# A change to a kernel

A Trainium2 kernel in Tile. Each change is traced through the code before it is run; then its result is given, and at the end why.

## The inputs

From the reference program:

~~~python
kernel_name = 'mk_adj_preln_d2_adj_512_f156f6'
def setup_inputs(seed: int = 0):
    np.random.seed(seed)
    _w = jnp.asarray
    def _rec_inputs():
        import jax
        import jax.numpy as jnp
        _gk = jax.random.key(seed)
        x = -0.0001117 + 0.9999 * jax.random.normal(jax.random.fold_in(_gk, 1), (64, 256, 512), jnp.float32)
        _w = (1.0 + jnp.arange(256, dtype=jnp.float32)) ** -0.5
        _w = _w / _w.mean()
        _pij = jnp.clip(0.0625 * _w[:, None] * _w[None, :], 0.0, 1.0)
        _a = jax.random.uniform(jax.random.fold_in(_gk, 2), (256, 256)) < _pij
        adj = _a.astype(jnp.int32)
        return x, adj
    x, adj = _rec_inputs()
    def _L0_gnn_setup():
        import jax, jax.numpy as jnp
        import numpy as np
        B, N, F, F1 = (1024, 75, 512, 256)
        NEG = -1000000000.0
        ALPHA = 0.2
        key = jax.random.key(seed)
        k1, k2, k3, k4 = jax.random.split(key, 4)
        X = jax.random.normal(k1, (B, N, F), dtype=jnp.float32)
        A = jax.random.randint(k2, (N, N), 0, 2, dtype=jnp.int32)
        W = jax.random.normal(k3, (F, F1), dtype=jnp.float32) * (1.0 / np.sqrt(F))
        a = jax.random.normal(k4, (2, F1, 1), dtype=jnp.float32) * (1.0 / np.sqrt(F1))
        return {'X': X, 'A': A, 'W': W, 'a': a}
    _L0_gnn_all = _L0_gnn_setup()
    _L0_gnn_in = {k: v for k, v in _L0_gnn_all.items() if k in ('W', 'a', )}
    del _L0_gnn_all
    def _L1_gnn_setup():
        import jax, jax.numpy as jnp
        import numpy as np
        D_MODEL = 512
        NUM_HEADS = 8
        D_HEAD = D_MODEL // NUM_HEADS
        B, N = (4, 2048)
        key = jax.random.key(seed)
        ks = jax.random.split(key, 10)
        s = 1.0 / np.sqrt(D_MODEL)
        inp = {'h': jax.random.normal(ks[0], (B, N, D_MODEL), dtype=jnp.float32), 'adj': jax.random.randint(ks[1], (N, N), 0, 2, dtype=jnp.int32), 'Wq': jax.random.uniform(ks[2], (D_MODEL, D_MODEL), jnp.float32, -s, s), 'bq': jax.random.uniform(ks[3], (D_MODEL,), jnp.float32, -s, s), 'Wk': jax.random.uniform(ks[4], (D_MODEL, D_MODEL), jnp.float32, -s, s), 'bk': jax.random.uniform(ks[5], (D_MODEL,), jnp.float32, -s, s), 'Wv': jax.random.uniform(ks[6], (D_MODEL, D_MODEL), jnp.float32, -s, s), 'bv': jax.random.uniform(ks[7], (D_MODEL,), jnp.float32, -s, s), 'Wo': jax.random.uniform(ks[8], (D_MODEL, D_MODEL), jnp.float32, -s, s), 'bo': jax.random.uniform(ks[9], (D_MODEL,), jnp.float32, -s, s)}
        return inp
    _L1_gnn_all = _L1_gnn_setup()
    _L1_gnn_in = {k: v for k, v in _L1_gnn_all.items() if k in ('Wq', 'bq', 'Wk', 'bk', 'Wv', 'bv', 'Wo', 'bo', )}
    del _L1_gnn_all
    return {
        "x": x,
        "adj": adj,
        "L0_gnn_W": _L0_gnn_in["W"],
        "L0_gnn_a": _L0_gnn_in["a"],
        "L1_gnn_Wq": _L1_gnn_in["Wq"],
        "L1_gnn_bq": _L1_gnn_in["bq"],
        "L1_gnn_Wk": _L1_gnn_in["Wk"],
        "L1_gnn_bk": _L1_gnn_in["bk"],
        "L1_gnn_Wv": _L1_gnn_in["Wv"],
        "L1_gnn_bv": _L1_gnn_in["bv"],
        "L1_gnn_Wo": _L1_gnn_in["Wo"],
        "L1_gnn_bo": _L1_gnn_in["bo"],
    }
~~~

## The kernel

This version passes the check below. Parts that the changes do not touch are left out, as marked.

~~~python
from contextlib import ExitStack
import concourse.bass as bass
import concourse.tile as tile
from concourse import mybir
from concourse.masks import make_identity
from concourse._compat import with_exitstack
F32 = mybir.dt.float32
I32 = mybir.dt.int32
AF = mybir.ActivationFunctionType
ALU = mybir.AluOpType
AX = mybir.AxisListType
P = 128
EPS = 1e-5
ALPHA = 0.2
NEG = -1000000000.0
MASKED = -1e30
LARGEST_SCORE = 64.0
LARGEST_VALUE = 1e6
class Remembers:
    def __init__(self, engine):
        self.engine, self.last = engine, None
    def __getattr__(self, operation):
        def call(*args, **kwargs):
            instruction = getattr(self.engine, operation)(*args, **kwargs)
            self.last = instruction.ins.name
            return instruction
        return call
def two_gnn_layers(tc, *args):
    nc = tc.nc
    with tc.tile_pool(name="verdict", bufs=1) as pool:
        wrong = pool.tile([1, 1], I32, name="wrong")
        bounded(tc, *args, wrong)
        again = nc.values_load(wrong[0:1, 0:1], min_val=0, max_val=1)
        with tc.If(again > 0):
            tc.strict_bb_all_engine_barrier()
            any_inputs(tc, *args)
# ... lines 37 to 54 left out
):
    nc = tc.nc
    vector, scalar, gpsimd = (Remembers(e) for e in (nc.vector, nc.scalar, nc.gpsimd))
    B, N, D = x.shape
    F1 = w0.shape[1]
    DH = 64
    HP = D // P
    NT = N // P
    GB = 2
    GT = GB * NT
    TOK = GB * N
    NG = B // GB
    QH = 4
    NQ = D // DH // QH
    S = 32
    scale = 1.0 / DH**0.5
    const = ctx.enter_context(tc.tile_pool(name="const", bufs=1))
    big = ctx.enter_context(tc.tile_pool(name="big", bufs=2))
    att = ctx.enter_context(tc.tile_pool(name="att", bufs=2))
    small = ctx.enter_context(tc.tile_pool(name="small", bufs=6))
    psum = ctx.enter_context(tc.tile_pool(name="psum", bufs=1, space=bass.MemoryType.PSUM))
    dram = ctx.enter_context(tc.tile_pool(name="dram", bufs=2, space=bass.MemoryType.DRAM))
    def mm(name):
        return psum.tile([P, 512], F32, tag="turn", name=name, bufs=5)
    def held_bank(n, name):
        return psum.tile([P, 512], F32, tag=f"held{n}", name=name, bufs=1)
    def after(instruction, name):
        tc.add_manual_dep(
            instruction.ins, name,
            mybir.DependencyInfo(mybir.DependencyClass.NoSync, mybir.DependencyReason.DATA),
            reason="the engine's order",
        )
    def not_sooner(engine, operation, *args, **kwargs):
        last = engine.last
        after(getattr(engine, operation)(*args, **kwargs), last)
    before = []
    def in_order(instruction):
        if before:
            after(instruction, before.pop())
        before.append(instruction.ins.name)
    def matmul(*args, **kwargs):
        in_order(nc.tensor.matmul(*args, **kwargs))
    def transpose(*args):
        in_order(nc.tensor.transpose(*args))
    xg = x.rearrange("(g b) (t p) d -> g b p t d", b=GB, p=P)
    og = out.rearrange("(g b) (t p) d -> g b p t d", b=GB, p=P)
    xs = {}
    def load(g, b):
        xs[g, b] = big.tile([P, NT, D], F32, tag="x", name=f"x{g}_{b}", bufs=7)
        nc.sync.dma_start(xs[g, b], xg[g, b])
    load(0, 0)
    load(0, 1)
    ident = const.tile([P, P], F32, name="ident")
    make_identity(nc, ident)
    w0_sb = const.tile([P, HP, F1 + 2], F32, name="w0_sb")
    nc.sync.dma_start(w0_sb[:, :, 2:], w0.rearrange("(c p) o -> p c o", p=P))
    maskT = const.tile([P, NT, N], F32, name="maskT")
    bad = const.tile([P, 2, NT], F32, name="bad")
    adj_i = att.tile([P, NT, N], I32, tag="e", name="adj_i")
    nc.sync.dma_start(adj_i, adj.rearrange("(t p) k -> p t k", p=P))
    a_b = att.tile([P, 2, F1], F32, tag="xn", name="a_b")
# ... lines 116 to 118 left out
    prod = att.tile([P, F1], F32, tag="r", name="prod", bufs=1)
    for c in range(HP):
        for s in range(2):
            vector.scalar_tensor_tensor(
                prod, w0_sb[:, c, 2:], 1.0, a_b[:, s, :], op0=ALU.mult, op1=ALU.mult,
                accum_out=w0_sb[:, c, s : s + 1],
            )
    edge = att.tile([P, NT, N], F32, tag="e", name="edge")
    vector.tensor_scalar(edge, adj_i, 0.0, None, op0=ALU.not_equal)
    pt = mm("pt_mask").rearrange("p (k q) -> p k q", k=NT)
    for kb in range(NT):
        for t in range(NT):
# ... lines 131 to 138 left out
    for g in (1, 2):
        for b in range(GB):
            load(g, b)
    W11, W12, W21, W22, T2, T3, T4 = range(7)
    T1 = W12
    w_sb = {}
    for name, src in (("q", wqT), ("k", wkT), ("v", wvT)):
        w_sb[name] = const.tile([P, 2, 7, D // 2], F32, name=f"w{name}_sb")
# ... lines 147 to 151 left out
    w_sb["o"] = const.tile([P, 2, 7, D // 2], F32, name="wo_sb")
    bv_col = const.tile([P, 2, 2], F32, name="bv_col")
    rows = woT.rearrange("(q j h d) o -> j h d q o", j=QH, h=2, d=S)
    bv_rows = bv.rearrange("(q j h d) -> j h d q", j=QH, h=2, d=S)
    for j in range(QH):
        for half in range(2):
            nc.sync.dma_start(w_sb["o"][j * S : (j + 1) * S, half, :4, :], rows[j, half])
            nc.sync.dma_start(bv_col[j * S : (j + 1) * S, half, :], bv_rows[j, half])
    bcol = {}
    for name, src in (("q", bq), ("k", bk)):
        bcol[name] = const.tile([P, HP], F32, name=f"b{name}_sb")
        nc.sync.dma_start(bcol[name], src.rearrange("(c p) -> p c", p=P))
    b_out = const.tile([P, D], F32, name="b_out")
# ... lines 165 to 167 left out
    rexp = const.tile([P, NT], F32, name="rexp")
    gpsimd.memset(rexp, -0.5)
    ones = const.tile([P, P], F32, name="ones")
    gpsimd.memset(ones, 1.0)
    def weight_sums(name):
        w = w_sb[name]
        not_sooner(vector, "tensor_sub", w[:, :, T3, :], w[:, :, W22, :], w[:, :, W12, :])
        vector.tensor_sub(w[:, :, T1, :], w[:, :, W12, :], w[:, :, W11, :])
        vector.tensor_sub(w[:, :, T2, :], w[:, :, W22, :], w[:, :, T1, :])
        vector.tensor_sub(w[:, :, T4, :], w[:, :, W21, :], w[:, :, T2, :])
    def last_bias():
        pb = mm("pb")
        b = att.tile([P, 2, 2, P], F32, tag="kept", name="bv_wide")
        for q in range(NQ):
            for half in range(2):
                gpsimd.tensor_scalar(
                    b[:, half, q, :], ones, bv_col[:, half, q : q + 1], None, op0=ALU.mult
                )
                matmul(
                    pb, b[:, half, q, :], w_sb["o"][:, half, 2 * q : 2 * q + 2, :],
                    start=(q == 0 and half == 0), stop=(q == NQ - 1 and half == 1),
                )
        vector.tensor_add(b_out, pb, b_out)
    def judge():
        part = const.tile([P, 10], F32, name="part")
        vector.memset(part, 0.0)
        room = att.tile([P, 2 * HP + 1, P], F32, tag="p", name="room", bufs=1)
        heads = room[:, 2 * HP, :]
# ... lines 196 to 199 left out
        def bank(name):
            return mm(name).rearrange("p (h o) -> p h o", h=HP)
        for n, name in enumerate(("q", "k")):
            gram = bank(f"gram_{name}")
            for hp in range(HP):
# ... lines 205 to 209 left out
            vector.tensor_mul(
                power[name], gram, heads[:, None, :].to_broadcast([P, HP, P])
            )
            yield
        for i in range(3):
            for n, name in enumerate(("q", "k")):
                square = bank(f"square_{name}{i}")
                for hp in range(HP):
                    a = power[name][:, hp, :]
                    matmul(square[:, hp, :], a, a, start=True, stop=True)
                if i < 2:
                    vector.tensor_copy(power[name], square)
                else:
                    scalar.activation(
                        power[name], square, AF.Square, accum_out=part[:, 8 + n : 9 + n]
                    )
                yield
        def squares(col, *srcs):
            sums = small.tile([P, HP], F32, tag="sums", name=f"sums{col}", bufs=2)
            for i, src in enumerate(srcs):
                to = mm(f"squares{col}_{i}")[:, : src.free_size()]
                if len(src.shape) == 3:
                    to = to.rearrange("p (a b) -> p a b", a=src.shape[1])
                scalar.activation(to, src, AF.Square, accum_out=sums[:, i : i + 1])
            vector.reduce_sum(part[:, col : col + 1], sums[:, : len(srcs)], axis=AX.X)
        squares(3, *[w_sb["v"][:, :, i, :] for i in range(HP)])
        yield
        for i in range(2):
            squares(i, w0_sb[:, :, i])
        squares(2, *[w0_sb[:, c, 2:] for c in range(HP)])
        squares(4, bcol["q"])
        squares(5, bcol["k"])
        squares(6, bv_col)
        vector.reduce_max(part[:, 7:8], bad.rearrange("p a t -> p (a t)"), axis=AX.X)
        yield
        total = mm("total")[:, :10]
        matmul(total, ones, part, start=True, stop=True)
        norm = const.tile([P, 10], F32, name="norm")
        vector.tensor_scalar(norm, total, 1e-30, None, op0=ALU.add)
        power = const.tile([P, 10], F32, name="power")
        gpsimd.memset(power, 0.5)
        gpsimd.memset(power[:, 7:8], 1.0)
        gpsimd.memset(power[:, 8:10], 1.0 / 32)
        gpsimd.tensor_tensor(norm, norm, power, op=ALU.pow)
        yield
        root = float(D) ** 0.5
        test = const.tile([P, 5], F32, name="test")
        side = const.tile([P, 2], F32, name="side")
        vector.tensor_add(test[:, 0:1], norm[:, 0:1], norm[:, 1:2])
        vector.tensor_scalar(
            test[:, 0:1], test[:, 0:1], root / LARGEST_SCORE, None, op0=ALU.mult
        )
        vector.tensor_scalar(side, norm[:, 8:10], root, None, op0=ALU.mult)
        vector.tensor_add(side, side, norm[:, 4:6])
        vector.tensor_mul(test[:, 1:2], side[:, 0:1], side[:, 1:2])
        vector.tensor_scalar(
            test[:, 1:2], test[:, 1:2], scale / LARGEST_SCORE, None, op0=ALU.mult
        )
        vector.tensor_scalar(
            test[:, 2:3], norm[:, 2:3], root / LARGEST_VALUE, None, op0=ALU.mult
        )
        vector.scalar_tensor_tensor(
            test[:, 3:4], norm[:, 3:4], root, norm[:, 6:7], op0=ALU.mult, op1=ALU.add
        )
        vector.tensor_scalar(
            test[:, 3:4], test[:, 3:4], 1.0 / LARGEST_VALUE, None, op0=ALU.mult
        )
        vector.tensor_scalar(test[:, 4:5], norm[:, 7:8], 2.0, None, op0=ALU.mult)
        vector.tensor_scalar(test, test, 1.0, None, op0=ALU.is_le)
        held = const.tile([P, 1], F32, name="held")
        vector.tensor_reduce(held, test, axis=AX.X, op=ALU.min)
        vector.tensor_scalar(wrong, held[0:1, :], -1.0, 1.0, op0=ALU.mult, op1=ALU.add)
        yield
    GAP = "gap"
    def stats(mv, src, t, name):
        st = small.tile([P, 6], F32, tag="st", name=f"st{name}_{t}")
        if vector.last:
            not_sooner(vector, "bn_stats", st, src[t])
        else:
            vector.bn_stats(st, src[t])
        vector.bn_aggr(mv[:, t, :], st)
    def norm_T(src, mv, name, by_pe):
        xn, turned = {}, {}
        def norm(b):
            tiles = slice(b * NT, (b + 1) * NT)
            ve = small.tile([P, NT], F32, tag="ve", name=f"ve{name}_{b}")
            vector.tensor_scalar(ve, mv[:, tiles, 1], EPS, None, op0=ALU.add)
            rstd = small.tile([P, NT], F32, tag="rstd", name=f"rstd{name}_{b}")
            gpsimd.tensor_tensor(rstd, ve, rexp, op=ALU.pow)
            for t in range(NT):
                r = b * NT + t
                xn[r] = att.tile([P, D], F32, tag="xn", name=f"xn{name}_{r}", bufs=2)
                not_sooner(
                    vector, "tensor_scalar", xn[r], src[r], mv[:, r, 0:1], rstd[:, t : t + 1],
                    op0=ALU.subtract, op1=ALU.mult,
                )
        def turn(b):
            tiles = range(b * NT, (b + 1) * NT)
            if by_pe:
                for t in tiles:
                    turned[t] = mm(f"pt{name}_{t}").rearrange("p (c n) -> p c n", c=HP)
                    for c in range(HP):
                        transpose(turned[t][:, c, :], xn[t][:, c * P : (c + 1) * P], ident)
                return
            J = P // S
            xt = att.tile([P, J, HP, NT, S], F32, tag="xt", name=f"xt{name}_{b}")
            moved = att.tile([P, J, HP, NT, S], F32, tag="moved", name=f"moved{name}_{b}")
            passed = dram.tile([P, J, HP * NT * S], F32, tag="passed", name=f"passed{name}_{b}")
            for t in tiles:
                not_sooner(
                    vector, "transpose",
                    xt[:, :, :, t % NT, :], xn[t].rearrange("p (c j a) -> p j c a", j=J, a=S),
                )
                turned[t] = moved[:, :, :, t % NT, :].rearrange("p i c n -> p c i n")
            nc.sync.dma_start(passed, xt.rearrange("p j c t n -> p j (c t n)"))
            for j in range(J):
                nc.sync.dma_start(
                    moved[j * S : (j + 1) * S].rearrange("a i c t n -> a i (c t n)"),
                    passed.rearrange("(i a) j e -> j a i e", a=S)[j],
                )
        def put(b, dst):
            for t in range(NT):
                to = dst[:, :, t * P : (t + 1) * P]
                if not by_pe:
                    to = to.rearrange("p c (i n) -> p c i n", n=S)
                if by_pe:
                    scalar.activation(to, turned[b * NT + t], AF.Relu)
                else:
                    not_sooner(scalar, "activation", to, turned[b * NT + t], AF.Relu)
        return norm, turn, put
    def operand_sums(engine, quads, sums):
        a11, a12, a21, a22 = quads
        not_sooner(engine, "tensor_add", sums[:, 0], a21, a22)
        engine.tensor_sub(sums[:, 1], sums[:, 0], a11)
        engine.tensor_sub(sums[:, 2], a11, a21)
        engine.tensor_sub(sums[:, 3], a12, sums[:, 1])
    def seven(quads, sums):
        a11, a12, _, a22 = quads
        s1, s2, s3, s4 = (sums[:, i] for i in range(4))
        return {
            1: (a11, W11), 2: (a12, W21), 3: (s4, W22), 4: (a22, T4),
            5: (s1, T1), 6: (s2, T2), 7: (s3, T3),
        }
    operands = {}
    def first_layer(g):
        by_pe = g == 0
        xt = [xs[g, b][:, t, :] for b in range(GB) for t in range(NT)]
        mv = small.tile([P, GT, 2], F32, tag="mv", name=f"mv0_{g}")
        for t in range(GT):
            stats(mv, xt, t, f"0_{g}")
        norm, turn, put = norm_T(xt, mv, f"0_{g}", by_pe)
        H = big.tile([P, GT, F1 + 3], F32, tag="H", name=f"H_{g}", bufs=1)
        gpsimd.memset(H[:, :, F1 + 2 :], 1.0)
        hT = [
            big.tile([P, HP, N], F32, tag="hT0", name=f"hT0_{g}_{b}", bufs=1) for b in range(GB)
        ]
        norm(0)
        yield GAP
        turn(0)
        norm(1)
        yield GAP
        turn(1)
        yield GAP
        yield GAP
        put(0, hT[0])
        yield GAP
        for r in range(GT):
            b, t = divmod(r, NT)
            ph = mm(f"ph_{g}_{r}")[:, : F1 + 2]
            for c in range(HP):
                matmul(
                    ph, hT[b][:, c, t * P : (t + 1) * P], w0_sb[:, c, :],
                    start=(c == 0), stop=(c == HP - 1),
                )
            scalar.copy(H[:, r, : F1 + 2], ph)
            gpsimd.tensor_add(xt[r][:, F1:], H[:, r, 2 : F1 + 2], xt[r][:, F1:])
            if r == NT - 1:
                put(1, hT[1])
            yield
        pn = mm(f"pn_{g}")
        for t in range(GT):
            transpose(pn[:, t * P : (t + 1) * P], H[:, t, 0:1].to_broadcast([P, P]), ident)
        pT = {}
        for b in range(GB):
            e = att.tile([P, NT, N], F32, tag="e", name=f"e_{g}_{b}")
# ... lines 395 to 398 left out
                )
            vector.scalar_tensor_tensor(e, e, ALPHA, e, op0=ALU.mult, op1=ALU.max)
            scalar.activation(e, e, AF.Exp)
            vector.tensor_mul(e, e, maskT)
            pT[b] = e
        yield
        yield GAP
        mv = small.tile([P, GT, 2], F32, tag="mv", name=f"mv1_{g}")
        norm, turn, put = norm_T(xt, mv, f"1_{g}", by_pe)
        for r in range(GT):
            b, t = divmod(r, NT)
            po = mm(f"po_{g}_{r}")[:, : F1 + 1]
            for kb in range(NT):
                matmul(
                    po, pT[b][:, kb, t * P : (t + 1) * P], H[:, b * NT + kb, 2:],
                    start=(kb == 0), stop=(kb == NT - 1),
                )
            ri = small.tile([P, 1], F32, tag="ri", name=f"ri_{g}_{r}")
            vector.reciprocal(ri, po[:, F1:])
            vector.scalar_tensor_tensor(
                xt[r][:, :F1], po[:, :F1], ri, xt[r][:, :F1], op0=ALU.mult, op1=ALU.add
            )
            stats(mv, xt, r, f"1_{g}")
            if r == 2:
                norm(0)
            elif r == 3:
                turn(0)
            yield
        hT = big.tile([P, HP, TOK], F32, tag="hT1", name=f"hT1_{g}")
        norm(1)
        yield GAP
        turn(1)
        yield GAP
        put(0, hT[:, :, :N])
        yield GAP
        put(1, hT[:, :, N:])
        sums = big.tile([P, 4, 2, N], F32, tag="sums", name=f"sums_{g}", bufs=1)
        quads = [
            hT[:, 2 * c : 2 * c + 2, r * N : (r + 1) * N] for r in range(2) for c in range(2)
        ]
        operand_sums(gpsimd, quads, sums)
        operands[g] = seven(quads, sums)
        yield
    def residual(g):
        for b in range(GB):
            for t in range(NT):
                xt = xs[g, b][:, t, :]
                gpsimd.tensor_add(xt, xt, b_out)
    places = [f"place{i}" for i in range(8)]
    def place(shape, name):
        tag = places.pop(0)
        return big.tile(shape, F32, tag=tag, name=name, bufs=1), tag
    qkv = {}
    turn = [0]
    def project(g):
        ops = operands.pop(g)
        for name in ("q", "k", "v"):
            shape = [P, NT, D] if name == "v" else [P, HP, N]
            dst = {}
            for b in range(GB):
                dst[b], tag = place(shape, f"{name}_{g}_{b}")
                qkv[name, g, b] = dst[b], tag
            turn[0] = 1 - turn[0]
            def blocks(bank):
                return bank.rearrange("p (o n) -> p o n", o=2)
            def product(out, i, start):
                a, w = ops[i][0], w_sb[name][:, :, ops[i][1], :]
                for o in range(2):
                    cols = slice(o * P, (o + 1) * P)
                    for c in range(2):
                        of, by = (a[:, c, cols], w[:, c, :]) if name == "v" else (w[:, c, cols], a[:, c, :])
                        matmul(
                            out[:, o, :], of, by, start=start and o == c == 0, stop=o == c == 1,
                            skip_group_check=True,
                        )
            def part(b, half):
                if name == "v":
                    return dst[b][:, :, half * D // 2 : (half + 1) * D // 2]
                return dst[b][:, 2 * half : 2 * half + 2, :]
            def take(to, bank, half):
                if name == "v":
                    scalar.copy(to, bank)
                    return
                for o in range(2):
                    i = 2 * half + o
                    scalar.activation(
                        to[:, o, :], bank[:, o, :], AF.Identity,
                        bias=bcol[name][:, i : i + 1], scale=1.0,
                    )
            def kept(bank, half, i):
                s = att.tile([P, 2, N], F32, tag="kept", name=f"kept{i}_{name}_{g}")
                take(s, bank, half)
                return s
            first = blocks(held_bank(turn[0], f"p{name}1_{g}"))
            product(first, 1, True)
            p1 = kept(first, 0, 0)
            yield
            second = blocks(mm(f"p{name}2_{g}"))
            product(second, 2, True)
            vector.tensor_add(part(0, 0), second, p1)
            yield
            product(first, 6, False)
            p16 = kept(first, 0, 1)
            yield
            second = blocks(held_bank(1 - turn[0], f"p{name}7_{g}"))
            product(second, 7, True)
            p7 = kept(second, 1, 2)
            yield
            product(first, 5, False)
            vector.tensor_add(part(1, 1), first, p7)
            yield
            product(second, 4, False)
            vector.tensor_add(part(1, 0), second, p16)
            yield
            product(first, 3, False)
            take(part(0, 1), first, 1)
            yield
    def scores(g, b, quad):
        (q, q_tag), (k, k_tag) = (qkv[name, g, b] for name in "qk")
        name = f"{g}_{b}_{quad}"
        p = att.tile([P, QH, NT, N], F32, tag="p", name=f"p_{name}", bufs=1)
        ps = att.tile([P, QH, N], F32, tag="ps", name=f"ps_{name}", bufs=1)
        for i in range(QH // 2):
            hp = quad * QH // 2 + i
            sc = [mm(f"sc_{name}_{2 * i + j}").rearrange("p (k n) -> p k n", k=NT) for j in range(2)]
            for kb in range(NT):
                for j in range(2):
                    rows = slice(j * DH, (j + 1) * DH)
                    matmul(
                        sc[j][:, kb, :], k[rows, hp, kb * P : (kb + 1) * P], q[rows, hp, :],
                        start=True, stop=True,
                    )
            pair = p[:, 2 * i : 2 * i + 2]
            for j in range(2):
                scalar.activation(pair[:, j], sc[j], AF.Exp, scale=scale)
            vector.tensor_mul(pair, pair, maskT[:, None, :, :].to_broadcast([P, 2, NT, N]))
            gpsimd.tensor_add(ps[:, 2 * i : 2 * i + 2, :], pair[:, :, 0, :], pair[:, :, 1, :])
        if quad == NQ - 1:
            places.extend((q_tag, k_tag))
        return p, ps
    oTs = {}
    def weigh(g, b, quad, p, ps):
        v, v_tag = qkv["v", g, b]
        name = f"{g}_{b}_{quad}"
        if quad == 0:
            oTs[g, b] = big.tile([P, HP, N], F32, tag="oT", name=f"oT_{g}_{b}", bufs=1)
        oT = oTs[g, b] if quad == 0 else oTs.pop((g, b))
        pr = mm(f"pr_{name}").rearrange("p (h n) -> p h n", h=2)
        for half in range(2):
            for kb in range(NT):
                for j in range(QH):
                    c0 = (quad * QH + j) * DH + half * S
                    matmul(
                        pr[j * S : (j + 1) * S, half, :], v[:, kb, c0 : c0 + S], p[:, j, kb, :],
                        start=(kb == 0), stop=(kb == NT - 1),
                    )
        total = held_bank(2, f"total_{name}")[:, :N]
        for j in range(QH):
            matmul(
                total[j * S : (j + 1) * S, :], ones[:, :S], ps[:, j, :], start=True, stop=True
            )
        r = att.tile([P, N], F32, tag="r", name=f"r_{name}", bufs=1)
        vector.reciprocal(r, total)
        vector.tensor_mul(
            oT[:, 2 * quad : 2 * quad + 2, :], pr, r[:, None, :].to_broadcast([P, 2, N])
        )
        if quad == NQ - 1:
            places.append(v_tag)
            quads = [
                oT[:, 2 * c : 2 * c + 2, r * P : (r + 1) * P] for r in range(2) for c in range(2)
            ]
            sums = big.tile([P, 4, 2, P], F32, tag="o_sums", name=f"o_sums_{g}_{b}", bufs=1)
            operand_sums(vector, quads, sums)
            operands["o", g, b] = seven(quads, sums)
    def outputs(g, b):
        xt, ops = xs[g, b], operands.pop(("o", g, b))
        def product(out, i, start):
            a, w = ops[i]
            for c in range(2):
                matmul(
                    out, a[:, c, :], w_sb["o"][:, c, w, :],
                    start=start and c == 0, stop=(c == 1), skip_group_check=True,
                )
        def add(t, half, out):
            to = xt[:, t, half * D // 2 : (half + 1) * D // 2]
            vector.tensor_add(to, out, to)
        first = held_bank(2, f"py1_{g}_{b}")[:, : D // 2]
        product(first, 1, True)
        add(0, 0, first)
        yield
        second = mm(f"py2_{g}_{b}")[:, : D // 2]
        product(second, 2, True)
        add(0, 0, second)
        yield
        product(first, 6, False)
        add(1, 0, first)
        yield
        second = mm(f"py7_{g}_{b}")[:, : D // 2]
        product(second, 7, True)
        add(1, 1, second)
        yield
        product(first, 5, False)
        add(1, 1, first)
        yield
        product(second, 4, False)
        add(1, 0, second)
        yield
        product(first, 3, False)
        add(0, 1, first)
        nc.sync.dma_start(og[g, b], xt)
        yield
    none = iter(())
    def run(part):
        for _ in part:
            pass
    verdict = judge()
    for piece, _ in enumerate(first_layer(0)):
        if piece == 9:
            next(verdict)
        if piece == 14:
            last_bias()
            next(verdict)
        if piece == 16:
            weight_sums("q")
    residual(0)
    short = first_layer(1) if NG > 1 else none
    for i, _ in enumerate(project(0)):
        if i in (1, 8, 15):
            weight_sums("kvo"[i // 7])
        next(short, None)
        next(verdict, None)
    run(verdict)
    run(short)
    steps = ("uosuoosuosoosuos", "uusususususu", "uosoosuosoosuos", "uusususususu")
    waiting, late = None, none
    for g in range(NG):
        projected = project(g + 1) if g + 1 < NG else none
        short = first_layer(g + 2) if g + 2 < NG else none
        for step, parts in enumerate(steps):
            b, quad = divmod(step, NQ)
            if waiting is not None:
                weigh(*waiting)
                if waiting[2] == NQ - 1:
                    late = outputs(*waiting[:2])
            waiting = (g, b, quad, *scores(g, b, quad))
            if step == 1 and g + 1 < NG:
                residual(g + 1)
            if step % 2 and g + 3 < NG:
                load(g + 3, b)
            for part in parts:
                if part == "u":
                    next(projected, None)
                elif part == "o":
                    next(late, None)
                else:
                    next(short, None)
        run(projected)
        run(short)
    weigh(*waiting)
    run(outputs(*waiting[:2]))
@with_exitstack
def any_inputs(
    ctx: ExitStack,
    tc: tile.TileContext,
# ... lines 663 to 675 left out
):
    nc = tc.nc
    B, N, D = x.shape
    F1 = w0.shape[1]
    DH = 64
    HP = D // P
    NT = N // P
    GB = 2
    GT = GB * NT
    TOK = GB * N
    NG = B // GB
    scale = 1.0 / DH**0.5
    const = ctx.enter_context(tc.tile_pool(name="any_const", bufs=1))
    setup = ctx.enter_context(tc.tile_pool(name="any_setup", bufs=1))
    big = ctx.enter_context(tc.tile_pool(name="any_big", bufs=1))
    att = ctx.enter_context(tc.tile_pool(name="any_att", bufs=3))
    small = ctx.enter_context(tc.tile_pool(name="any_small", bufs=6))
    psum = ctx.enter_context(tc.tile_pool(name="any_psum", bufs=1, space=bass.MemoryType.PSUM))
    def ps(name, tag, bufs):
        return psum.tile([P, 512], F32, tag=tag, name=name, bufs=bufs)
    xg = x.rearrange("(g b) (t p) d -> g p (b t) d", b=GB, p=P)
    og = out.rearrange("(g b) (t p) d -> g p (b t) d", b=GB, p=P)
    def load(g):
        t = big.tile([P, GT, D], F32, tag="x", name="x")
        nc.sync.dma_start(t, xg[bass.ds(g, 1)].rearrange("g p t d -> p (g t) d"))
        return t
    ident = const.tile([P, P], F32, name="ident")
    make_identity(nc, ident)
    adj_i = setup.tile([P, NT, N], I32, name="adj_i")
    nc.sync.dma_start(adj_i, adj.rearrange("(t p) k -> p t k", p=P))
    w0_sb = const.tile([P, HP, F1 + 2], F32, name="w0_sb")
    nc.sync.dma_start(w0_sb[:, :, :F1], w0.rearrange("(c p) o -> p c o", p=P))
    a_b = setup.tile([P, 2, F1], F32, name="a_b")
    nc.sync.dma_start(
# ... lines 710 to 712 left out
    for name, src in (("q", wqT), ("k", wkT), ("v", wvT), ("o", woT)):
        w_sb[name] = const.tile([P, HP, D], F32, name=f"w{name}_sb")
        nc.sync.dma_start(w_sb[name], src.rearrange("(c p) o -> p c o", p=P))
    bcol = {}
    for name, src in (("q", bq), ("k", bk)):
        bcol[name] = const.tile([P, HP], F32, name=f"b{name}_sb")
        nc.sync.dma_start(bcol[name], src.rearrange("(c p) -> p c", p=P))
    brow = {}
    for name, src in (("v", bv), ("o", bo)):
        brow[name] = const.tile([P, D], F32, name=f"b{name}_sb")
# ... lines 723 to 725 left out
    neg0 = const.tile([P, NT, N], F32, name="neg0")
    nc.vector.tensor_scalar(neg0, adj_i, -1.0, 1.0, op0=ALU.mult, op1=ALU.add)
    nc.vector.tensor_scalar(neg0, neg0, NEG, None, op0=ALU.mult)
    neg1 = const.tile([P, NT, N], F32, name="neg1")
    nc.vector.tensor_scalar(neg1, adj_i, 0.0, MASKED, op0=ALU.is_equal, op1=ALU.mult)
    edge = setup.tile([P, NT, N], F32, name="edge")
    nc.vector.tensor_scalar(edge, adj_i, 0.0, None, op0=ALU.not_equal)
    has = const.tile([P, NT], F32, name="has")
    nc.vector.reduce_max(has, edge, axis=AX.X)
    has_r = const.tile([P, NT], F32, name="has_r")
    nc.vector.reciprocal(has_r, has)
    nc.vector.tensor_mul(has, has, has_r)
    prod = setup.tile([P, F1], F32, name="prod")
    for c in range(HP):
        for s in range(2):
            nc.vector.scalar_tensor_tensor(
                prod, w0_sb[:, c, :F1], 1.0, a_b[:, s, :], op0=ALU.mult, op1=ALU.mult,
                accum_out=w0_sb[:, c, F1 + s : F1 + s + 1],
            )
    rexp = const.tile([P, GT], F32, name="rexp")
    nc.gpsimd.memset(rexp, -0.5)
    def norm_T(src, g, layer, hT):
        mv = small.tile([P, GT, 2], F32, tag="mv", name=f"mv{layer}")
        for t in range(GT):
            st = small.tile([P, 6], F32, tag="st", name=f"st{layer}_{t}")
            nc.vector.bn_stats(st, src[:, t, :])
            nc.vector.bn_aggr(mv[:, t, :], st)
        ve = small.tile([P, GT], F32, tag="ve", name=f"ve{layer}")
        nc.vector.tensor_scalar(ve, mv[:, :, 1], EPS, None, op0=ALU.add)
        rstd = small.tile([P, GT], F32, tag="rstd", name=f"rstd{layer}")
        nc.gpsimd.tensor_tensor(rstd, ve, rexp, op=ALU.pow)
        yield
        xn = {}
        def normed(t):
            xn[t] = att.tile([P, D], F32, tag="xn", name=f"xn{layer}_{t}")
            nc.vector.tensor_scalar(
                xn[t], src[:, t, :], mv[:, t, 0:1], rstd[:, t : t + 1],
                op0=ALU.subtract, op1=ALU.mult,
            )
        normed(0)
        for t in range(GT):
            if t + 1 < GT:
                normed(t + 1)
            yield
            pt = ps(f"pt{layer}_{t}", "mm", 3).rearrange("p (c t) -> p c t", c=HP)
            for c in range(HP):
                nc.tensor.transpose(pt[:, c, :], xn[t][:, c * P : (c + 1) * P], ident)
            nc.scalar.activation(hT[:, :, t * P : (t + 1) * P], pt, AF.Relu)
        yield
    def transposed(p, name):
        pp = ps(f"pp_{name}", "tr", 2).rearrange("p (k q) -> p k q", k=NT)
        for kb in range(NT):
            for t in range(NT):
                nc.tensor.transpose(
                    pp[:, kb, t * P : (t + 1) * P], p[:, t, kb * P : (kb + 1) * P], ident
                )
        pT = att.tile([P, NT, N], F32, tag="pT", name=f"pT_{name}")
        nc.scalar.copy(pT, pp)
        return pT
    def exp_rows(p, mult, name):
        mx = small.tile([P, NT], F32, tag="mx", name=f"mx_{name}")
        nc.vector.reduce_max(mx, p, axis=AX.X)
        nm = small.tile([P, NT], F32, tag="nm", name=f"nm_{name}")
        nc.vector.tensor_scalar(nm, mx, -mult, None, op0=ALU.mult)
        rs = small.tile([P, NT], F32, tag="rs", name=f"rs_{name}")
# ... lines 791 to 795 left out
        ri = small.tile([P, NT], F32, tag="ri", name=f"ri_{name}")
        nc.vector.reciprocal(ri, rs)
        return ri
    def layer0(g, x1):
        xt = load(g)
        hT = big.tile([P, HP, TOK], F32, tag="hT0", name="hT0", bufs=1)
        yield from norm_T(xt, g, 0, hT)
        H = big.tile([P, GT, F1 + 2], F32, tag="H", name="H", bufs=1)
        for t in range(GT):
            ph = ps(f"ph_{t}", "mm", 3)[:, : F1 + 2]
            for c in range(HP):
                nc.tensor.matmul(
                    ph, hT[:, c, t * P : (t + 1) * P], w0_sb[:, c, :],
                    start=(c == 0), stop=(c == HP - 1),
                )
            nc.scalar.copy(H[:, t, :], ph)
            nc.vector.tensor_add(x1[:, t, F1:], H[:, t, :F1], xt[:, t, F1:])
            yield
        e, ri = {}, {}
        for b in range(GB):
            pn = ps(f"pn_{b}", "mm", 3)
            for kb in range(NT):
                nc.tensor.transpose(
# ... lines 819 to 821 left out
            e[b] = att.tile([P, NT, N], F32, tag="e", name=f"e_{b}", bufs=2)
# ... lines 823 to 835 left out
                po = ps(f"po_{b}_{t}", "mm", 3)[:, :F1]
# ... lines 837 to 846 left out
    def project(g, x1, q, k, v):
        hT = big.tile([P, HP, TOK], F32, tag="hT1", name="hT1", bufs=1)
        yield from norm_T(x1, g, 1, hT)
        nc.gpsimd.tensor_add(x1, x1, brow["o"][:, None, :].to_broadcast([P, GT, D]))
        for name, dst in (("q", q), ("k", k)):
            for o in range(HP):
                pq = ps(f"p{name}_{o}", "mm", 3)
                for c in range(HP):
                    nc.tensor.matmul(
                        pq, w_sb[name][:, c, o * P : (o + 1) * P], hT[:, c, :],
                        start=(c == 0), stop=(c == HP - 1),
                    )
                nc.vector.tensor_scalar(
                    dst[:, o, :], pq, bcol[name][:, o : o + 1], None, op0=ALU.add
                )
                yield
        for t in range(GT):
            pv = ps(f"pv_{t}", "mm", 3)
            for c in range(HP):
                nc.tensor.matmul(
                    pv, hT[:, c, t * P : (t + 1) * P], w_sb["v"][:, c, :],
                    start=(c == 0), stop=(c == HP - 1),
                )
            nc.vector.tensor_add(v[:, t, :], pv, brow["v"])
            yield
    class Group:
        def __init__(self, g):
            self.g = g
            self.x1 = big.tile([P, GT, D], F32, tag="x1", name="x1")
            self.q = big.tile([P, HP, TOK], F32, tag="q", name="q")
            self.k = big.tile([P, HP, TOK], F32, tag="k", name="k")
            self.v = big.tile([P, GT, D], F32, tag="v", name="v")
            self.p, self.pT, self.pa = {}, {}, {}
            self.work = self.before_attention()
        def before_attention(self):
            yield from layer0(self.g, self.x1)
            yield from project(self.g, self.x1, self.q, self.k, self.v)
        def advance(self, n):
            for _ in range(n):
                next(self.work, None)
        def finish(self):
            for _ in self.work:
                pass
        def scores(self, i):
            b, h = divmod(i, 2 * HP)
            hp, r0 = h // 2, (h % 2) * DH
            rows = slice(r0, r0 + DH)
            name = f"1_{b}_{h}"
            sc = ps(f"sc_{name}", "sc", 2).rearrange("p (t k) -> p t k", t=NT)
            for t in range(NT):
                nc.tensor.matmul(
                    sc[:, t, :],
                    self.q[rows, hp, b * N + t * P : b * N + (t + 1) * P],
                    self.k[rows, hp, b * N : (b + 1) * N],
                    start=True, stop=True,
                )
            p = att.tile([P, NT, N], F32, tag="p", name=f"p_{name}")
            nc.vector.tensor_add(p, sc, neg1)
            ri = exp_rows(p, scale, name)
            for t in range(NT):
                nc.vector.tensor_scalar(
                    p[:, t, :], p[:, t, :], ri[:, t : t + 1], None, op0=ALU.mult
                )
            self.p[i] = p
        def turn(self, i):
            self.pT[i] = transposed(self.p.pop(i), f"1_{i}")
        def weigh(self, i):
            b, h = divmod(i, 2 * HP)
            hp, j = divmod(h, 2)
            if i == 0:
                self.oT = big.tile([P, HP, TOK], F32, tag="oT", name="oT", bufs=1)
            if j == 0:
                self.pa = ps(f"pa_{i}", "pa", 1)[:, :N]
            pT = self.pT.pop(i)
            for kb in range(NT):
                nc.tensor.matmul(
                    self.pa[j * DH : (j + 1) * DH, :],
                    self.v[:, b * NT + kb, h * DH : (h + 1) * DH], pT[:, kb, :],
                    start=(kb == 0), stop=(kb == NT - 1),
                )
            if j == 1:
                nc.vector.tensor_copy(self.oT[:, hp, b * N : (b + 1) * N], self.pa)
        def outputs(self, b):
            for t in range(b * NT, (b + 1) * NT):
                py = ps(f"py_{t}", "mm", 3)
                for hp in range(HP):
                    nc.tensor.matmul(
                        py, self.oT[:, hp, t * P : (t + 1) * P], w_sb["o"][:, hp, :],
                        start=(hp == 0), stop=(hp == HP - 1),
                    )
                nc.vector.scalar_tensor_tensor(
                    self.x1[:, t, :], py, has[:, t % NT : t % NT + 1], self.x1[:, t, :],
                    op0=ALU.mult, op1=ALU.add,
                )
            r = slice(b * NT, (b + 1) * NT)
            nc.gpsimd.dma_start(
                og[bass.ds(self.g, 1)].rearrange("g p t d -> p (g t) d")[:, r, :],
                self.x1[:, r, :],
            )
# ... lines 946 to 955 left out
_INS = [
# ... lines 957 to 960 left out
_SWAPPED = {"L1_gnn_Wq", "L1_gnn_Wk", "L1_gnn_Wv", "L1_gnn_Wo"}
def kernel(**inputs):
# ... lines 963 to 969 left out
    for name in _INS:
# ... lines 971 to 973 left out
        args.append(nc.dram_tensor(f"in_{name}_dram", a.shape, _mybir.dt.from_np(a.dtype), kind="ExternalInput").ap())
    shape = tuple(inputs["x"].shape)
    args.append(nc.dram_tensor("out_0_dram", shape, F32, kind="ExternalOutput").ap())
# ... lines 977 to 981 left out
~~~

## The check

Each version is built for the chip and then run in the instruction-level simulator with its race detector on. The run must end, and the outputs must be finite and agree with the reference within bounds. A version can fail by a data race, a semaphore race, a deadlock, NaN or inf, wrong values, a read of memory that it has not written, or a refusal by the build. The simulator fills memory that was never written with NaN and refuses most reads of bytes that still belong to an earlier tile. Tile gives a tile its slot at its first write; tiles of one tag take their slots in the order in which the code first writes them, while other ready work may be reordered; a deadlock over slots is found when the kernel is built. The race detector takes semaphore waits and drains, with what follows from them, as order. Queue order serves between TensorE's matmuls and transposes, except in the row-tile case below; on another engine it does not order a compute instruction's write after an earlier compute instruction's read, whatever the distance. It also counts as data races, when nothing orders them, two engines on one PSUM bank and 32-partition quadrant, reads included; two matmuls from different row tiles of one tiling mode into one bank and quadrant; and two Pool instructions in which different Q7 cores both read or both write the same 16 partitions, the cores being counted from each operand's start partition. A wait on an engine's compute instruction covers its earlier compute instructions. Most reads of SBUF or PSUM bytes last written under another tensor's name are refused, padding included.

## Change 1, to the kernel above

~~~diff
--- before.py
+++ after.py
@@ -100,7 +100,7 @@
     og = out.rearrange("(g b) (t p) d -> g b p t d", b=GB, p=P)
     xs = {}
     def load(g, b):
-        xs[g, b] = big.tile([P, NT, D], F32, tag="x", name=f"x{g}_{b}", bufs=7)
+        xs[g, b] = big.tile([P, NT, D], F32, tag="x", name=f"x{g}_{b}", bufs=8)
         nc.sync.dma_start(xs[g, b], xg[g, b])
     load(0, 0)
     load(0, 1)
@@ -280,7 +280,6 @@
         vector.tensor_reduce(held, test, axis=AX.X, op=ALU.min)
         vector.tensor_scalar(wrong, held[0:1, :], -1.0, 1.0, op0=ALU.mult, op1=ALU.add)
         yield
-    GAP = "gap"
     def stats(mv, src, t, name):
         st = small.tile([P, 6], F32, tag="st", name=f"st{name}_{t}")
         if vector.last:
@@ -312,7 +311,7 @@
                         transpose(turned[t][:, c, :], xn[t][:, c * P : (c + 1) * P], ident)
                 return
             J = P // S
-            xt = att.tile([P, J, HP, NT, S], F32, tag="xt", name=f"xt{name}_{b}")
+            xt = att.tile([P, J, HP, NT, S], F32, tag="xt", name=f"xt{name}_{b}", bufs=1)
             moved = att.tile([P, J, HP, NT, S], F32, tag="moved", name=f"moved{name}_{b}")
             passed = dram.tile([P, J, HP * NT * S], F32, tag="passed", name=f"passed{name}_{b}")
             for t in tiles:
@@ -351,40 +350,36 @@
             5: (s1, T1), 6: (s2, T2), 7: (s3, T3),
         }
     operands = {}
-    def first_layer(g):
-        by_pe = g == 0
+    hT0 = {}
+    def first_norm(g):
         xt = [xs[g, b][:, t, :] for b in range(GB) for t in range(NT)]
         mv = small.tile([P, GT, 2], F32, tag="mv", name=f"mv0_{g}")
-        for t in range(GT):
-            stats(mv, xt, t, f"0_{g}")
-        norm, turn, put = norm_T(xt, mv, f"0_{g}", by_pe)
+        norm, turn, put = norm_T(xt, mv, f"0_{g}", g == 0)
+        for b in range(GB):
+            for t in range(NT):
+                stats(mv, xt, b * NT + t, f"0_{g}")
+            norm(b)
+            yield
+            turn(b)
+            yield
+        for b in range(GB):
+            hT0[g, b] = big.tile([P, HP, N], F32, tag="hT0", name=f"hT0_{g}_{b}", bufs=1)
+            put(b, hT0[g, b])
+            yield
+    def first_layer(g):
+        xt = [xs[g, b][:, t, :] for b in range(GB) for t in range(NT)]
         H = big.tile([P, GT, F1 + 3], F32, tag="H", name=f"H_{g}", bufs=1)
         gpsimd.memset(H[:, :, F1 + 2 :], 1.0)
-        hT = [
-            big.tile([P, HP, N], F32, tag="hT0", name=f"hT0_{g}_{b}", bufs=1) for b in range(GB)
-        ]
-        norm(0)
-        yield GAP
-        turn(0)
-        norm(1)
-        yield GAP
-        turn(1)
-        yield GAP
-        yield GAP
-        put(0, hT[0])
-        yield GAP
         for r in range(GT):
             b, t = divmod(r, NT)
             ph = mm(f"ph_{g}_{r}")[:, : F1 + 2]
             for c in range(HP):
                 matmul(
-                    ph, hT[b][:, c, t * P : (t + 1) * P], w0_sb[:, c, :],
+                    ph, hT0[g, b][:, c, t * P : (t + 1) * P], w0_sb[:, c, :],
                     start=(c == 0), stop=(c == HP - 1),
                 )
             scalar.copy(H[:, r, : F1 + 2], ph)
             gpsimd.tensor_add(xt[r][:, F1:], H[:, r, 2 : F1 + 2], xt[r][:, F1:])
-            if r == NT - 1:
-                put(1, hT[1])
             yield
         pn = mm(f"pn_{g}")
         for t in range(GT):
@@ -402,9 +397,9 @@
             vector.tensor_mul(e, e, maskT)
             pT[b] = e
         yield
-        yield GAP
+        yield
         mv = small.tile([P, GT, 2], F32, tag="mv", name=f"mv1_{g}")
-        norm, turn, put = norm_T(xt, mv, f"1_{g}", by_pe)
+        norm, turn, put = norm_T(xt, mv, f"1_{g}", g == 0)
         for r in range(GT):
             b, t = divmod(r, NT)
             po = mm(f"po_{g}_{r}")[:, : F1 + 1]
@@ -426,11 +421,11 @@
             yield
         hT = big.tile([P, HP, TOK], F32, tag="hT1", name=f"hT1_{g}")
         norm(1)
-        yield GAP
+        yield
         turn(1)
-        yield GAP
+        yield
         put(0, hT[:, :, :N])
-        yield GAP
+        yield
         put(1, hT[:, :, N:])
         sums = big.tile([P, 4, 2, N], F32, tag="sums", name=f"sums_{g}", bufs=1)
         quads = [
@@ -540,9 +535,13 @@
     def weigh(g, b, quad, p, ps):
         v, v_tag = qkv["v", g, b]
         name = f"{g}_{b}_{quad}"
-        if quad == 0:
-            oTs[g, b] = big.tile([P, HP, N], F32, tag="oT", name=f"oT_{g}_{b}", bufs=1)
-        oT = oTs[g, b] if quad == 0 else oTs.pop((g, b))
+        total = mm(f"total_{name}")[:, :N]
+        for j in range(QH):
+            matmul(
+                total[j * S : (j + 1) * S, :], ones[:, :S], ps[:, j, :], start=True, stop=True
+            )
+        r = att.tile([P, N], F32, tag="r", name=f"r_{name}", bufs=1)
+        vector.reciprocal(r, total)
         pr = mm(f"pr_{name}").rearrange("p (h n) -> p h n", h=2)
         for half in range(2):
             for kb in range(NT):
@@ -552,21 +551,12 @@
                         pr[j * S : (j + 1) * S, half, :], v[:, kb, c0 : c0 + S], p[:, j, kb, :],
                         start=(kb == 0), stop=(kb == NT - 1),
                     )
-        total = held_bank(2, f"total_{name}")[:, :N]
-        for j in range(QH):
-            matmul(
-                total[j * S : (j + 1) * S, :], ones[:, :S], ps[:, j, :], start=True, stop=True
-            )
-        r = att.tile([P, N], F32, tag="r", name=f"r_{name}", bufs=1)
-        vector.reciprocal(r, total)
-        vector.tensor_mul(
-            oT[:, 2 * quad : 2 * quad + 2, :], pr, r[:, None, :].to_broadcast([P, 2, N])
-        )
+        oT = big.tile([P, 2, N], F32, tag=f"oT{quad}", name=f"oT_{name}", bufs=1)
+        vector.tensor_mul(oT, pr, r[:, None, :].to_broadcast([P, 2, N]))
+        oTs[quad] = oT
         if quad == NQ - 1:
             places.append(v_tag)
-            quads = [
-                oT[:, 2 * c : 2 * c + 2, r * P : (r + 1) * P] for r in range(2) for c in range(2)
-            ]
+            quads = [oTs[c][:, :, r * P : (r + 1) * P] for r in range(2) for c in range(2)]
             sums = big.tile([P, 4, 2, P], F32, tag="o_sums", name=f"o_sums_{g}_{b}", bufs=1)
             operand_sums(vector, quads, sums)
             operands["o", g, b] = seven(quads, sums)
@@ -607,53 +597,62 @@
         add(0, 1, first)
         nc.sync.dma_start(og[g, b], xt)
         yield
-    none = iter(())
     def run(part):
         for _ in part:
             pass
     verdict = judge()
+    norms = (piece for g in range(NG) for piece in first_norm(g))
+    for _ in range(5):
+        next(norms)
     for piece, _ in enumerate(first_layer(0)):
-        if piece == 9:
+        if 1 <= piece <= 5:
+            next(norms, None)
+        if piece == 4:
             next(verdict)
-        if piece == 14:
+        elif piece == 9:
             last_bias()
             next(verdict)
-        if piece == 16:
+        elif piece == 11:
             weight_sums("q")
     residual(0)
-    short = first_layer(1) if NG > 1 else none
-    for i, _ in enumerate(project(0)):
+    products, pieces = project(0), first_layer(1) if NG > 1 else iter(())
+    for i, part in enumerate("nssnssssssssnsnsss---"):
+        next(products)
         if i in (1, 8, 15):
             weight_sums("kvo"[i // 7])
-        next(short, None)
+        if part != "-":
+            next(norms if part == "n" else pieces, None)
         next(verdict, None)
     run(verdict)
-    run(short)
-    steps = ("uosuoosuosoosuos", "uusususususu", "uosoosuosoosuos", "uusususususu")
-    waiting, late = None, none
+    steps = ("Suuunuonuonuuo", "Sssnuosuosouso", "Sususuososuos", "sSsuuousouounuonsu")
+    waiting, late = None, iter(())
     for g in range(NG):
-        projected = project(g + 1) if g + 1 < NG else none
-        short = first_layer(g + 2) if g + 2 < NG else none
+        products = project(g + 1) if g + 1 < NG else iter(())
+        pieces = first_layer(g + 2) if g + 2 < NG else iter(())
         for step, parts in enumerate(steps):
             b, quad = divmod(step, NQ)
             if waiting is not None:
                 weigh(*waiting)
                 if waiting[2] == NQ - 1:
                     late = outputs(*waiting[:2])
-            waiting = (g, b, quad, *scores(g, b, quad))
-            if step == 1 and g + 1 < NG:
-                residual(g + 1)
-            if step % 2 and g + 3 < NG:
-                load(g + 3, b)
             for part in parts:
                 if part == "u":
-                    next(projected, None)
+                    next(products, None)
                 elif part == "o":
                     next(late, None)
+                elif part == "s":
+                    next(pieces, None)
+                elif part == "n":
+                    next(norms, None)
                 else:
-                    next(short, None)
-        run(projected)
-        run(short)
+                    waiting = (g, b, quad, *scores(g, b, quad))
+            if step == 0 and g + 1 < NG:
+                residual(g + 1)
+            if step % 2 == 0 and g + 3 < NG:
+                load(g + 3, b)
+        run(products)
+        run(pieces)
+    run(late)
     weigh(*waiting)
     run(outputs(*waiting[:2]))
 @with_exitstack
~~~

### Trace

1. Hunks in order.
- `load`: tag "x" goes from 7 to 8 slots of [128, 2, 512] fp32, 4096 B each.
- `GAP` goes away; its yields become plain yields.
- tag "xt" goes from 2 slots to 1, also 4096 B.
- `first_layer` is split: `first_norm(g)` holds stats, norm, turn and put of layer 0, writing `hT0[g, b]` (tag "hT0", 1 slot) and tags "mv", "xn", "xt", "moved".
- `weigh`: `total` moves from `held_bank(2)` to the "turn" banks, ahead of `pr`; `oT` becomes two tiles, tags oT0 and oT1.
- The driver: `norms` chains all `first_norm` generators; new piece numbers 4, 9, 11; the string "nssnssssssssnsnsss---"; new `steps`; residual at step 0, loads at even steps, `run(late)`.

2. Space. Tag x adds 4096 B and xt drops 4096 B. oT was 4 x 256 x 4 = 4096 B and is now two of 2 x 256 x 4 = 2048 B. Net zero. PSUM keeps its tags: five "turn" and three held banks, eight in all, since `outputs` still uses held2.

3. `weigh`: does `total` in a turn bank upset anything? `total` is read by `vector.reciprocal(r, total)`, `pr` by the `tensor_mul`, both in the same call, so both banks can be released. The matmuls for `total` use all 128 rows (`ones[:, :S]`), in four column groups at partitions 0, 32, 64, 96; there are no differing row tiles. In `tensor_mul(oT, pr, ...)` only `pr` is in PSUM. Both oT halves are written before `operand_sums` at quad 1, and `seven` keeps views of those same tiles. The next oT0 write comes in the next b's quad 0, after `outputs` has begun; its reads must be traced eventually, taken up in step 5.

4. Places. `project` yields 7 per name, 21 in all. The u counts in `steps` are 7, 3, 4, 7 = 21. Eight tags, six taken by `project(0)`. Q of the next group pops the two left at step 0; K starts at the 8th u in step 1, after S has appended q and k of b=0. V starts at the 15th u in step 3, with the v tag of b=0 and q, k of b=1 returned. The one left plus v of b=1, returned at the next step 0, serve the next Q. The list never runs empty.

5. Outputs. The o counts are 3, 4, 3, 4, so each seven-piece `outputs` finishes within two steps. `outputs(g, 0)` is created at step 2 and finishes in step 3; `weigh(g, 1, 0)` at step 3 writes a new oT0 before the last four pieces of `outputs(g, 0)` are traced. Is that a slot cycle? Those pieces read `a` for i = 7, 5, 4, 3: 7, 5, 3 read sums, but 4 is `a22`, a view of oT1 only (r=1, c=1). The oT0 views are a11 and a21; a11 is product 1, in the first three pieces, and a21 is read only by `operand_sums`. oT1 is next rewritten at the next step 0, after all seven. This closes.

6. Loads. Groups 0 to 2 fill six slots, group 3 the other two. `load(4, 0)` at g=1 step 0 needs x(0,0), stored by g=0 step 3; `load(4, 1)` at step 2 needs x(0,1), stored by g=1 step 1. `first_norm(3)` first runs at g=0 step 3, after both loads. This closes.

7. hT0 with one slot. The first five `next(norms)` give norm(0), turn(0), norm(1), turn(1), put(0) of group 0. Piece 1 of `first_layer(0)`, after r=0 and r=1, calls put(1); r=2 reads `hT0[0, 1]` afterwards. Pieces 2 to 5 give norm(0), turn(0), norm(1), turn(1) of group 1. In the string, i=0 is put(0), i=1, 2 are r=0, 1, i=3 is put(1), i=4, 5 are r=2, 3. This slot is reused in a sound order.

8. Tag "xn": `xn[r] = att.tile([P, D], ..., tag="xn", ..., bufs=2)`. One `norm(b)` writes NT = 2 tiles, both slots, and only `turn(b)` reads them. Can another norm come between a norm and its turn, now that two generators share the tag? `first_layer` yields: 1-4 projection rows, 5 pn and e, 6 empty, 7 po r=0, 8 r=1, 9 r=2 with norm(0), 10 r=3 with turn(0), 11 norm(1), 12 turn(1), 13 put(0), 14 put(1) and sums.
In `first_layer(0)`, group 1's four norm and turn calls fall at pieces 2 to 5, while layer 1's norms begin at piece 8. No overlap.
In the steady steps, the s counts are 0, 5, 5, 4. Step 2 ends with norm(0), turn(0); step 3 starts with norm(1), turn(1), put(0), then n, n are norm(0), turn(0) of the following group. No overlap there either.

9. The start-up string, by index: n at 0, 3, 12, 14; s at 1, 2, 4 to 11, 13, 15 to 17. The tenth s, at i=11, is turn(0) of "1_1". The norms calls number ten before the loop, i=0 and i=3 are the 11th and 12th (put(0), put(1) of group 1), so i=12 is the 13th: `first_norm(2)` starts, and norm(0) writes xn0_2_0 and xn0_2_1, both slots. Next, i=13 is the eleventh s: norm(1) of `first_layer(1)` writes xn1_1_2 and xn1_1_3. Only i=14 runs turn(0) of `first_norm(2)`, the reader of xn0_2_0 and xn0_2_1.

10. Could the scheduler pull that turn ahead? Group 2 is not by_pe, so turn calls `not_sooner(vector, "transpose", ...)`, which adds an edge from `vector.last`. At i=14, `next(products)` is V's first piece, which ends in `scalar.copy`, no vector work. The judge has twelve yields, two spent earlier and ten at i=0 to 9, so it is exhausted. `weight_sums` runs at i=15, later. Therefore `vector.last` is the `tensor_scalar` that writes xn1_1_3. That write is itself `not_sooner` than the one of xn1_1_2, which is after xn0_2_1 in code order.
The chain: the transpose of xn0_2_0 must follow the write of xn1_1_3; that must follow the write of xn1_1_2; that needs a slot of xn, held by xn0_2_0 and xn0_2_1; each is freed only by its transpose. The cycle is closed, and tiles of one tag take slots in code order, so no other choice of slot exists.

11. Remaining places. `weight_sums("q")` at piece 11 and `last_bias` at 9 match the old 16 and 14 less five removed gaps. `residual(g + 1)` at step 0 comes after `first_layer(g + 1)` has finished (14 s). `run(late)` before the last `weigh` drains what remains. The xt tag with one slot: each turn writes xt and its DMA reads it within the same call. Some lines of `first_layer` and `judge` are left out, but the yields and the xn tag used here are printed.

12. Weighing: only step 10 leaves a fault. It holds on every schedule, because the manual edges put the transposes behind the writes of xn1_1_2 and xn1_1_3, tiles of one tag take their slots in code order, and the slot count is 2. It concerns start-up alone and is met while the build assigns slots, before any data race or value could be seen. The forecast is a deadlock over the xn slots.

Verdict before the run: it deadlocks (chance of passing: 4 in 100).

### Result

The version deadlocked.

~~~text
DeadlockException: Deadlock detected!
Tile x4_0_1534 (needed by I-1535, InstDMACopy from kernel.py::104) is waiting for a slot of tag 'x' of pool 'big' (bufs=8); all of that tag's slots are held by x0_0_76, x0_1_78, x1_0_114, x1_1_116, x2_0_118, x2_1_120, x3_0_966, x3_1_1232.
Tile H_3_1584 (needed by I-1585, InstMemset from kernel.py::24) is waiting for a slot of tag 'H' of pool 'big' (bufs=1); all of that tag's slots are held by H_2_1016.
Tile xn1_1_2_786 (needed by I-787, InstTensorScalarPtr from kernel.py::24) is waiting for a slot of tag 'xn' of pool 'att' (bufs=2); all of that tag's slots are held by xn0_2_0_771, xn0_2_1_773.
If the tiles on a line above must be live at the same time, raise bufs= for their tag or give some of them another tag.
  line 976, in kernel: with _tile.TileContext(nc) as tc:
~~~

## Trying a fix

Steps 9 and 10 found it: xn1_1_2_786 waits for tag xn, whose two slots xn0_2_0_771 and xn0_2_1_773 hold. The x4_0_1534 and H_3_1584 lines likely follow from that stall. The repair tried here puts each norm's turn before another norm.

~~~diff
--- before.py
+++ after.py
@@ -617,5 +617,5 @@
     residual(0)
     products, pieces = project(0), first_layer(1) if NG > 1 else iter(())
-    for i, part in enumerate("nssnssssssssnsnsss---"):
+    for i, part in enumerate("nssnsssssssssssnns---"):
         next(products)
         if i in (1, 8, 15):
~~~

Pieces 11 to 13 of first_layer(1) now run at i=12 to 14, then norm(0) and turn(0) of group 2 at i=15 and 16, and put(1) at i=17. Each pair of xn tiles is read before the next pair is written, and moved1_1_0 has its put before moved0_2_0 is written. The string keeps 21 characters, four n and fourteen s, and no space is added. A fault later in the main loop, hidden so far, remains the risk. Chance of passing: 83 in 100.

The patched version passed the check.

The run confirms that the reordered string builds and passes in the simulator; the patched version was not run on a chip. The patch cures the fault and keeps every other part of change 1. It gives up group 2's earlier start: norm(0) and turn(0) move from i=12 and 14 to i=15 and 16. Swapping only the characters at i=13 and 14 would also pair them, untested here. No hunk was tested alone.

## Why change 1 failed

The rule that decides the case is that a slot is freed only after the last use of the tile in it, so no use of that tile may be ordered behind a write that waits for that slot. The cycle comes from the manual edges of `not_sooner` together with Tile giving the slots of one tag in the order in which the code first writes them.

One `norm(b)` fills tag "xn", and for every group but 0 the edge in its `turn(b)` pins the transposes behind the last vector instruction in code order. So no write of the tag that waits for a slot this `turn(b)` must free may be that instruction, or be ordered before it, when `turn(b)` is traced. Before change 1 both layers' norms of a group sat in one generator, and `first_layer(1)` was run to its end before `first_layer(2)` began. That order kept each norm next to its turn.

On a chip. The build stops while the instructions are being ordered, so no program exists and nothing reaches a chip.

The trace in hindsight. Steps 8 to 10 decided it: step 8 asked whether two generators sharing "xn" can interleave, step 9 placed the calls at start-up, and step 10 closed the cycle through `vector.last`.

The counts that it rests on hold on recount: 14 s and 4 n in the string, twelve yields in `judge` when its six printed `yield` lines are run through their loops, 14 in `first_layer`, 6 in `first_norm`, and 21 u per group. The yield counts cross partly omitted bodies of `judge` and `first_layer`, as step 11 says.

Step 6 closed the x loads, and x4_0 in the message does not contradict it, because the store that would free x0_0 waits for matmuls that `in_order` chains behind matmuls of `project(1)`, which need the result of the stalled norm. The patched version's pass supports steps 4, 5 and 7 for the simulator.

To carry over. When a change interleaves generators that share a pool tag, list the merged call order at start-up as well as in the steady loop. Where a second producer comes between a first producer and its reader, check that no manual edge puts that reader behind a write that waits for the reader's slot.
